# A change to a kernel

A Trainium2 kernel in raw Bass for eight cores. Each change is traced through the code before it is run; then its result is given, and at the end why.

## The inputs

From the reference program:

~~~python
kernel_name = 'mk_adaln_attn_ffn_d1_seqx_r8_202c52'
~~~

The reference program's inputs, by name, type and shape, before any split over the cores:

~~~text
x: float32 [32, 32, 256]
cond_2048: float32 [32, 256]
L0_cond_W_emb: float32 [256, 512]
L0_cond_b_emb: float32 [512]
L0_cond_g_norm: float32 [256]
L0_cond_W_qkv: float32 [256, 768]
L0_cond_g_q: float32 [16]
L0_cond_g_k: float32 [16]
L0_cond_W_out: float32 [256, 256]
L0_attn_w_qkv: float32 [768, 256]
L0_attn_b_qkv: float32 [768]
L0_attn_w_out: float32 [256, 256]
L0_attn_b_out: float32 [256]
L0_cond2_ada_w: float32 [256, 1536]
L0_cond2_ada_b: float32 [1536]
L0_cond2_qkv_w: float32 [256, 6144]
L0_cond2_qkv_b: float32 [6144]
L0_cond2_out_w: float32 [2048, 256]
L0_cond2_out_b: float32 [256]
L0_cond2_ffn_w1: float32 [256, 1024]
L0_cond2_ffn_b1: float32 [1024]
L0_cond2_ffn_w2: float32 [1024, 256]
L0_cond2_ffn_b2: float32 [256]
L0_ffn_w_gate_up: float32 [1408, 256]
L0_ffn_w_down: float32 [256, 704]
L0_ffn_norm_weight: float32 [256]
~~~

## The kernel

This version passes the check below. Parts that the changes do not touch are left out, as marked.

~~~python
from contextlib import ExitStack
import numpy as np
import concourse.bass as bass
from concourse import mybir
F32 = mybir.dt.float32
BF16 = mybir.dt.bfloat16
ALU = mybir.AluOpType
ACT = mybir.ActivationFunctionType
AX = mybir.AxisListType
CORES = 8
P = 128
NB, T, D = 32, 32, 256
B = NB // CORES
N = B * T
KD = D // P
H = 16
HD = D // H
QUAD = 32
NQ = P // QUAD
DH = 128
HG = 4
NG = H // HG
FF = 1024
KF = FF // P
F = 704
FH = F // 2
KB = (F + P - 1) // P
# ... lines 28 to 38 stand in the diff
        at[name] = (first, first + n)
# ... lines 40 to 52 stand in the diff
    with ExitStack() as ctx:
        def sb(name, shape, dt=F32):
            return ctx.enter_context(nc.sbuf_tensor(name, shape, dt))
        sems = {}
        def sem(name):
# ... lines 58 to 83 stand in the diff
        bk2 = sb("bk2", [P, 2, KD])
        mod = sb("mod", [P, 6 * D])
        shift1, scale1, gate1, shift2, scale2, gate2 = (mod[:, i * D:(i + 1) * D] for i in range(6))
        xsq, xn = sb("xsq", [P, KD, N]), sb("xn", [P, KD, N])
        rstd0 = sb("rstd0", [P, N])
        qk, sq = sb("qk", [P, 2 * D]), sb("sq", [P, 2 * D])
        hr = sb("hr", [P, 2 * H])
# ... lines 91 to 95 left out
        on, oT = sb("on", [P, B, HG * HD]), sb("oT", [P, KD, N])
        x1 = sb("x1", [P, D])
        xg = sb("xg", [P, D])
        stats, mv, rstd = sb("stats", [P, 6]), sb("mv", [P, 2]), sb("rstd", [P, 2])
        xm, xmod, xmT = sb("xm", [P, D]), sb("xmod", [P, D]), sb("xmT", [P, KD, N])
        qh, kh = [sb(f"qh{j}", [P, HG, N]) for j in range(2)], [sb(f"kh{j}", [P, HG, N]) for j in range(2)]
        vh, aT = [sb(f"vh{j}", [P, HG * DH]) for j in range(2)], [sb(f"aT{j}", [P, HG, N]) for j in range(2)]
        hsc, hpr, hpT = sb("hsc", [P, HG, T]), sb("hpr", [P, HG, T]), sb("hpT", [P, HG, N])
        hm, hi = sb("hm", [P, HG]), sb("hi", [P, HG])
# ... lines 105 to 117 stand in the diff
        qkv1_room = w_qkv1[:, :, :].rearrange("p k n -> p (k n)")
        sizes_room = [qkv1_room.bitcast(BF16)[:, 0:2 * F], qkv1_room.bitcast(BF16)[:, 2 * F:4 * F],
# ... lines 120 to 126 left out
        def bank(n, *shape, cols=512):
            t = ps[:, n, 0:cols]
            if len(shape) == 2:
                t = t.rearrange("p (a b) -> p a b", a=shape[0])
# ... lines 131 to 138 stand in the diff
        o_ps = bank(1, cols=HG * B * VW)
        o_by = bank(1, HG, B, VW, cols=HG * B * VW)
        oT_ps = bank(3, B, 2, T, cols=B * 2 * T)
        y2_ps = bank(0, cols=D)
# ... lines 143 to 155 stand in the diff
        hf_ps, y4_ps = [bank(HF_BANKS[m % 6], cols=N) for m in range(KF)], bank(4, cols=D)
        xqT_ps = bank(5, cols=KD * N // 2).bitcast(BF16)
# ... lines 158 to 160 left out
        down_ps = bank(7, cols=D)
        def by_seq(t):
# ... lines 163 to 196 stand in the diff
        @block.gpsimd
        def _(pool):
            G = nc.gpsimd
            G.memset(warm[:, :], 0.0).then_inc(sem("warm_set"), 1)
# ... lines 201 to 207 stand in the diff
            for l in range(2):
# ... lines 209 to 221 stand in the diff
            pool.wait_ge(sem("gate1_b"), 1)
            pool.wait_ge(sem("x1_made"), 1)
            G.tensor_tensor(xg[:, :], xg[:, :], x1[:, :], ALU.add).then_inc(sem("xg_biased"), 1)
            G.memset(hq[:, F:KB * P], 0.0).then_inc(sem("zeros_set"), 1)
            G.tensor_tensor(xc[:, :], gate2, ffn_b2, ALU.mult).then_inc(sem("gate2_b"), 1)
            pool.wait_ge(sem("gate2_b"), 1)
            pool.wait_ge(sem("xg_made"), 1)
            G.tensor_tensor(xc[:, :], xc[:, :], xg[:, :], ALU.add).then_inc(sem("xc_biased"), 1)
        @block.tensor
        def _(pe):
            mm, tr = nc.tensor.matmul, nc.tensor.transpose
            def accumulate(dst, pairs):
                for k, (w, m) in enumerate(pairs):
                    last = mm(dst, w, m, start=(k == 0), stop=(k == len(pairs) - 1))
                return last
            def keep_warm(n, b):
# ... lines 238 to 266 stand in the diff
                rr, cols, dst = FOLD[j]
                accumulate(dst, [(w1out[:, k, rr * P:(rr + 1) * P], w_qkv2[:, k, cols]) for k in range(KD)]
                           ).then_inc(sem("fold_made"), 1)
            def scores(l):
                for half in range(2):
                    for b in range(B):
                        for k in range(KD):
                            for g in range(half * NQ // 2, (half + 1) * NQ // 2):
                                pair, seq = slice(g * QUAD, (g + 1) * QUAD), slice(b * T, (b + 1) * T)
# ... lines 276 to 279 left out
            def head_out(l):
# ... lines 281 to 303 left out
                if l == 1:
# ... lines 305 to 320 stand in the diff
            pe.wait_ge(sem("kT_kept1"), 2)
            scores(1)
# ... lines 323 to 329 stand in the diff
            head_out(1)
# ... lines 331 to 339 left out
            accumulate(v_ps[1], [(oT[:, r, :], w_fold[:, r, 2 * D:3 * D]) for r in range(KD)]).then_inc(sem("v_made2"), 1)
# ... lines 341 to 357 stand in the diff
                    last = accumulate(dst[:, h * N:(h + 1) * N],
                                      [(w_qkv[g][:, k, c, h * DH:(h + 1) * DH], xmT[:, k, :]) for k in range(KD)])
                last.then_inc(sem(made), 1)
            def project_qk(g):
# ... lines 362 to 364 left out
                    pe.wait_ge(sem("qh_kept"), g - 1)
# ... lines 366 to 371 stand in the diff
                    pe.wait_ge(sem("vh_kept"), g)
                else:
                    pe.wait_ge(sem("mod_kept"), 2)
                accumulate(vh_ps, [(xmT[:, k, :], w_qkv[g][:, k, 2, :]) for k in range(KD)]).then_inc(sem("vh_made"), 1)
            def head_scores(g):
                pe.wait_ge(sem("kh_kept"), g + 1)
# ... lines 378 to 385 stand in the diff
                        last = mm(hsc_ps[seq, h * T:(h + 1) * T], qh[g % 2][:, h, seq], kh[g % 2][:, h, seq],
# ... lines 387 to 398 left out
            def project_out(g):
                loaded(pe, "in_w_out")
                pe.wait_ge(sem("aT_kept"), g + 1)
                for h in range(HG):
# ... lines 403 to 405 left out
                    last = mm(y3_ps, aT[g % 2][:, h, :], w_out[:, n, :], start=(n == 0), stop=(n == H - 1))
                if g == NG - 1:
# ... lines 408 to 422 stand in the diff
                attend(g - 1)
# ... lines 424 to 431 left out
            project_out(NG - 1)
# ... lines 433 to 445 stand in the diff
            last.then_inc(sem("y4_made"), 1)
            keep_warm(14, 7)
# ... lines 448 to 457 left out
            pe.wait_ge(sem("zeros_set"), 2)
# ... lines 459 to 463 left out
            for k in range(KB):
                if k % HB == 0:
                    pe.wait_ge(sem("hqT_kept"), k // HB + 1)
                last = mm(down_ps, hqT[:, k, :], wdnq[:, k, :], start=(k == 0), stop=(k == KB - 1))
            last.then_inc(sem("down_made"), 1)
# ... lines 469 to 474 stand in the diff
                act.wait_ge(sem(f"{made}_ln"), 1)
                f(dst, dst, ACT.Exp, scale=-0.5).then_inc(sem(made), 1)
            act.wait_ge(sem("eps_set"), 2)
            loaded(act, "in_pack1")
            f(xsq[:, :, :], xT, ACT.Square).then_inc(sem("xsq_made"), 1)
            def fill_values(l):
                act.wait_ge(sem(f"v_made{l}"), 1)
                act.wait_ge(sem("vblk_zeroed"), 2)
                for b in range(B):
                    seq = slice(b * T, (b + 1) * T)
                    last = f(vblk[l - 1][seq, :, b, 0:HD], heads(v_ps[l - 1][seq, :]), ACT.Copy)
# ... lines 486 to 495 stand in the diff
            def keep_fold(j):
# ... lines 497 to 505 stand in the diff
                for j in range(2):
# ... lines 507 to 514 left out
                last = f(qT[:, k, :], q2T_ps[k], ACT.Identity, bias=b_qk2[:, k:k + 1])
# ... lines 516 to 530 stand in the diff
                    act.wait_ge(sem("hscores"), g - 1)
# ... lines 532 to 541 left out
            def head_exp(g):
                act.wait_ge(sem("hshifted"), g + 1)
# ... lines 544 to 569 left out
            f(rg[:, FH:F], rg[:, FH:F], ACT.Square).then_inc(sem("relu_squared"), 1)
        @block.vector
        def _(dve):
            V = nc.vector
            at = {}
            def mark(name, step):
                at[name] = at["steps"] = at.get("steps", 0) + 1
            loaded(dve, "in_pack1")
            mark("gqk_made", V.tensor_tensor(kscale[:, 2:3], gq, gk, ALU.mult).then_inc(sem("vector_steps"), 1))
            V.tensor_scalar(bk2[:, 0, :], b_qk2[:, KD:2 * KD], even, None, ALU.mult)
            mark("bk2_made", V.tensor_scalar(bk2[:, 1, :], b_qk2[:, KD:2 * KD], odd, None, ALU.mult).then_inc(sem("vector_steps"), 1))
            dve.wait_ge(sem("vector_steps"), at["gqk_made"])
# ... lines 582 to 587 stand in the diff
                                                          ).then_inc(sem("vector_steps"), 1))
# ... lines 589 to 608 stand in the diff
# ... lines 609 to 611 left out
            def softmax(l):
# ... lines 613 to 616 left out
                for j in range(2):
                    hs = slice(j * H // 2, (j + 1) * H // 2)
                    dve.wait_ge(sem(f"scores{l}"), j + 1)
                    mark(f"max{l}", V.tensor_reduce(hmax[:, hs], s[:, j * HALF:(j + 1) * HALF], AX.X, ALU.max).then_inc(sem("vector_steps"), 1))
                    dve.wait_ge(sem("vector_steps"), at[f"max{l}"])
# ... lines 622 to 624 left out
                for j in range(2):
                    hs = slice(j * H // 2, (j + 1) * H // 2)
# ... lines 627 to 631 left out
                mark(f"rinv_made{l}", V.reciprocal(rinv[:, :].rearrange("p (t b) -> p t b", b=B), o_by[:, :, :, HD]).then_inc(sem("vector_steps"), 1))
                dve.wait_ge(sem("vector_steps"), at[f"rinv_made{l}"])
# ... lines 634 to 646 left out
            dve.wait_ge(sem("vector_steps"), at["bk2_made"])
            dve.wait_ge(sem("k2T_made"), 1)
            for e in range(2):
                V.scalar_tensor_tensor(kT2[:, :, :, e, :].rearrange("p k b t -> p (k b) t"),
                                       k2T_ps.rearrange("p k (b t) -> p (k b) t", t=T), (even, odd)[e],
                                       bk2[:, e, :].unsqueeze(2).broadcast_to([P, KD, N]),
                                       ALU.mult, ALU.add).then_inc(sem("kT_kept2"), 1)
# ... lines 654 to 658 left out
            mark("scales_made", V.tensor_scalar(scale1, scale1, 1.0, None, ALU.add).then_inc(sem("vector_steps"), 1))
            dve.wait_ge(sem("oT_made2"), 1)
# ... lines 661 to 669 stand in the diff
                dve.wait_ge(sem("vector_steps"), at[f"stats{n}"])
                V.bn_aggr(mv[:, :], stats[:, :]).then_inc(sem(f"mv{n}"), 1)
                dve.wait_ge(sem(f"mv{n}"), 1)
                mark(f"xm{n}", V.scalar_tensor_tensor(xm[:, :], src, mv[:, 0:1], scale, ALU.subtract, ALU.mult).then_inc(sem("vector_steps"), 1))
                dve.wait_ge(sem("vector_steps"), at[f"xm{n}"])
# ... lines 675 to 677 left out
            dve.wait_ge(sem("vector_steps"), at["scales_made"])
# ... lines 679 to 681 left out
            dve.wait_ge(sem("mod_kept"), NA - 1)
            mark("scales_made", V.tensor_scalar(scale2, scale2, 1.0, None, ALU.add).then_inc(sem("vector_steps"), 1))
            def keep_q(g):
                loaded(dve, "in_pack3")
                dve.wait_ge(sem("qh_made"), g + 1)
                if g >= 2:
                    dve.wait_ge(sem("hscores"), g - 1)
                V.tensor_tensor(qh[g % 2][:, :, :], qh_ps[g % 2].rearrange("p (h n) -> p h n", n=N),
                                qkv_b[:, g * HG:(g + 1) * HG].unsqueeze(2).broadcast_to([P, HG, N]), ALU.add
# ... lines 691 to 710 stand in the diff
                else:
                    dve.wait_ge(sem("zeros_set"), 1)
                for b in range(B):
                    seq = slice(b * T, (b + 1) * T)
                    last = V.transpose(hpT[seq, :, seq], hpr[seq, :, :])
                last.then_inc(sem("hpT_made"), 1)
            def keep_a(g):
                parts = 2 if g == NG - 1 else 1
                n = HG // parts
                for j in range(parts):
                    dve.wait_ge(sem("aT_made"), g + 1 + j)
                    hs, first = slice(j * n, (j + 1) * n), 2 * H + g * HG + j * n
# ... lines 723 to 726 left out
            def units():
                dve.wait_ge(sem("wsum_spread"), 1)
                for j, (_, _, n) in enumerate(WEIGHTS):
                    V.tensor_scalar(wstat[:, j:j + 1], wsum_ps[:, j:j + 1], 1.0 / n, 1e-5, ALU.mult, ALU.max
                                    ).then_inc(sem("wmean_made"), 1)
                dve.wait_ge(sem("wmean_made"), 2)
                mark("wscale_made", V.reciprocal(wstat[:, 2:4], wstat[:, 0:2]).then_inc(sem("vector_steps"), 1))
                mark("wstep_made", V.tensor_scalar(wstat[:, 4:6], wstat[:, 0:2], 1.0 / 127.0, None, ALU.mult).then_inc(sem("vector_steps"), 1))
                dve.wait_ge(sem("vector_steps"), at["wscale_made"])
            PIECES = [(wgu[:, 0, :], wguq[:, 0, :], 0), (wgu[:, 1, :], wguq[:, 1, :], 0), (wdn[:, :, :], wdnq, 1)]
            def quantise(piece, step):
# ... lines 738 to 740 left out
                                                              ).then_inc(sem("vector_steps"), 1))
                if step == 1:
                    dve.wait_ge(sem("vector_steps"), at[f"w_rounded{piece}"])
                    mark(f"w_capped{piece}", V.tensor_scalar(wq, w, ROUND, 1.0, ALU.subtract, ALU.min
                                                             ).then_inc(sem("vector_steps"), 1))
# ... lines 746 to 753 stand in the diff
# ... lines 754 to 761 left out
            def gated(y_ps, made, gate, base, ready, dst, name):
                dve.wait_ge(sem(made), 1)
                mark(f"{name}_gated", V.tensor_tensor(y_gated[:, :], y_ps, gate, ALU.mult).then_inc(sem("vector_steps"), 1))
                dve.wait_ge(sem("vector_steps"), at[f"{name}_gated"])
                dve.wait_ge(sem(ready), 1)
                V.tensor_tensor(dst[:, :], y_gated[:, :], base, ALU.add).then_inc(sem(f"{name}_made"), 1)
            dve.wait_ge(sem("vector_steps"), at["scales_made"])
# ... lines 769 to 780 left out
            dve.wait_ge(sem("vector_steps"), at["z_made"])
            mark("zmax_made", V.tensor_reduce(col[S_ZMAX], z[:, :], AX.X, ALU.max, apply_absolute_value=True).then_inc(sem("vector_steps"), 1))
            dve.wait_ge(sem("vector_steps"), at["zmax_made"])
            dve.wait_ge(sem("rstd3_made"), 1)
            mark("xmax_made", V.tensor_scalar(col[S_MAX], col[S_ZMAX], col[S_RSTD], 1e-5, ALU.mult, ALU.max).then_inc(sem("vector_steps"), 1))
            dve.wait_ge(sem("vector_steps"), at["xmax_made"])
            mark("xinv_made", V.reciprocal(col[S_F], col[S_MAX]).then_inc(sem("vector_steps"), 1))
            dve.wait_ge(sem("vector_steps"), at["xinv_made"])
            mark("xf_made", V.tensor_scalar(col[S_F], col[S_F], col[S_RSTD], 127.0, ALU.mult, ALU.mult).then_inc(sem("vector_steps"), 1))
            dve.wait_ge(sem("vector_steps"), at["xf_made"])
            mark("x_rounded", V.tensor_scalar(z[:, :], z[:, :], col[S_F], ROUND, ALU.mult, ALU.add).then_inc(sem("vector_steps"), 1))
            dve.wait_ge(sem("vector_steps"), at["x_rounded"])
            V.tensor_scalar(xq[:, :], z[:, :], ROUND, 127.0, ALU.subtract, ALU.min).then_inc(sem("xq_made"), 1)
            dve.wait_ge(sem("vector_steps"), at["wstep_made"])
            mark("xstep_made", V.tensor_scalar(col[S_STEP], col[S_MAX], wstat[:, 4:5], None, ALU.mult).then_inc(sem("vector_steps"), 1))
            dve.wait_ge(sem("vector_steps"), at["xstep_made"])
# ... lines 797 to 799 left out
            dve.wait_ge(sem("vector_steps"), at["xstep3_made"])
            first, second = slice(0, FH), slice(FH, F)
# ... lines 802 to 804 left out
            dve.wait_ge(sem("vector_steps"), at["up_gated"])
# ... lines 806 to 811 left out
                dve.wait_ge(sem("vector_steps"), at[f"hid_made{j}"])
                mark(f"hmax_made{j}", V.tensor_reduce(hmax2[:, j:j + 1], hid[:, half], AX.X, ALU.max, apply_absolute_value=True).then_inc(sem("vector_steps"), 1))
            dve.wait_ge(sem("vector_steps"), at["hmax_made1"])
            mark("hcap_made", V.tensor_scalar(col[S_MAX], hmax2[:, 0:1], hmax2[:, 1:2], 1e-5, ALU.max, ALU.max).then_inc(sem("vector_steps"), 1))
            dve.wait_ge(sem("vector_steps"), at["hcap_made"])
            mark("hinv_made", V.reciprocal(col[S_F], col[S_MAX]).then_inc(sem("vector_steps"), 1))
            dve.wait_ge(sem("vector_steps"), at["hinv_made"])
            mark("hf_scale", V.tensor_scalar(col[S_F], col[S_F], 127.0, None, ALU.mult).then_inc(sem("vector_steps"), 1))
            dve.wait_ge(sem("vector_steps"), at["hf_scale"])
# ... lines 821 to 823 left out
                                                      ).then_inc(sem("vector_steps"), 1))
            for j, (first, end, _, _) in enumerate(HALVES):
                dve.wait_ge(sem("vector_steps"), at[f"h_rounded{j}"])
                V.tensor_scalar(hq[:, first:end], hid[:, first:end], ROUND, 127.0, ALU.subtract, ALU.min).then_inc(sem("hq_made"), 1)
            mark("hstep_made", V.tensor_scalar(col[S_STEP], col[S_MAX], wstat[:, 5:6], None, ALU.mult).then_inc(sem("vector_steps"), 1))
            for j, (_, _, first, end) in enumerate(HALVES):
                dve.wait_ge(sem("hqT_made"), j + 1)
                V.tensor_scalar(hqT[:, first:end, :], hqT_ps[j], -128.0, None, ALU.max).then_inc(sem("hqT_kept"), 1)
            dve.wait_ge(sem("vector_steps"), at["hstep_made"])
            dve.wait_ge(sem("down_made"), 1)
            V.scalar_tensor_tensor(res[:, :], down_ps, col[S_STEP], x1[:, :], ALU.mult, ALU.add).then_inc(sem("result"), 1)
def layout(inputs):
    i = {n: np.asarray(v) for n, v in inputs.items()}
    def rows_first(w):
        return w.reshape(-1, P, w.shape[-1]).transpose(1, 0, 2)
    def column(v):
        return v.reshape(-1, P).T
    def small_heads(w):
# ... lines 842 to 861 stand in the diff
        x = i["x"][c * B:(c + 1) * B].reshape(N, D)
# ... lines 863 to 877 stand in the diff
# ... lines 878 to 888 left out
~~~

## The check

Each version is built for the chip and then run in the instruction-level simulator with its race detector on. The run must end, and the outputs must be finite and agree with the reference within bounds. A version can fail by a data race, a semaphore race, a deadlock, NaN or inf, wrong values, a read of memory that it has not written, or a refusal by the build. The simulator fills memory that was never written with NaN and refuses most reads of bytes that still belong to an earlier tile.

## Change 1, to the kernel above

~~~diff
--- before.py
+++ after.py
@@ -28,11 +28,12 @@
 ROUND = 12582912.0
 NEG = -1e30
 VW = HD + 1
-PACK1 = {"xT": KD * N, "b_emb": 2 * KD, "g_norm": KD, "gq": 1, "gk": 1, "even": 1, "odd": 1,
+PACK1 = {"xT": KD * N, "cond": KD * B, "b_emb": 2 * KD, "g_norm": KD, "gq": 1, "gk": 1, "even": 1, "odd": 1,
          "b_qk2": 2 * KD, "b_v2": KD}
-PACK2 = {"ident": P, "causal": P, "w1out": KD * D, "identp": KD * D}
 ROWS = {"ada_b": 6 * D, "b_out": D, "out_b": D, "ffn_b2": D, "norm_w": D}
-PACK3 = {"x": D, "qkv_b": 3 * H, "ffn_b1": KF}
+PACK3 = {"qkv_b": 3 * H, "ffn_b1": KF}
+ADA = 512
+NA = 6 * D // ADA
 def columns(pack):
     at, first = {}, 0
     for name, n in pack.items():
@@ -40,13 +41,12 @@
         first += n
     return at, first
 AT1, N1 = columns(PACK1)
-AT2, N2 = columns(PACK2)
 ATR, NR = columns(ROWS)
 AT3, N3 = columns(PACK3)
 SHAPES = {
-    "pack1": (P, N1), "pack2": (P, N2), "pack3": (P, N3), "rows": (1, NR),
-    "w_emb": (P, KD, 2 * D), "w_qkv1": (P, KD, 3 * D), "w_qkv2": (P, KD, 3 * D), "w_out2": (P, KD, D),
-    "cond_rep": (P, KD, N), "ada_w": (P, KD, 6 * D), "w_gate_up": (P, KD, 2 * F), "w_down": (P, KB, D),
+    "pack1": (P, N1), "pack3": (P, N3), "rows": (P, NR),
+    "w_emb": (2, P, KD, D), "w_qkv1": (KD, P, 3 * D), "w1out": (P, KD, D), "w_qkv2": (P, KD, 3 * D), "w_out2": (P, KD, D),
+    "ada_w": (NA, P, KD, ADA), "w_gate_up": (P, KD, 2 * F), "w_down": (P, KB, D),
     "w_qkv": (NG, P, KD, 3, HG * DH), "w_out": (P, H, D), "w_ff1": (P, KD, FF), "w_ff2": (P, KF, D),
 }
 def build(nc, a, out):
@@ -58,26 +58,26 @@
             if name not in sems:
                 sems[name] = ctx.enter_context(nc.semaphore(name))
             return sems[name]
-        pack1, pack2, pack3 = sb("pack1", [P, N1]), sb("pack2", [P, N2]), sb("pack3", [P, N3])
+        pack1, pack3 = sb("pack1", [P, N1]), sb("pack3", [P, N3])
         rows = sb("rows", [P, NR])
         def part(tile, at, name, k=None):
             t = tile[:, at[name][0]:at[name][1]]
             return t if k is None else t.rearrange("p (k n) -> p k n", k=k)
-        xT = part(pack1, AT1, "xT", KD)
+        xT, cond = part(pack1, AT1, "xT", KD), part(pack1, AT1, "cond", KD)
         b_emb, g_norm, gq, gk = (part(pack1, AT1, n) for n in ("b_emb", "g_norm", "gq", "gk"))
         even, odd, b_qk2, b_v2 = (part(pack1, AT1, n) for n in ("even", "odd", "b_qk2", "b_v2"))
-        ident, causal = (part(pack2, AT2, n) for n in ("ident", "causal"))
-        w1out, identp = part(pack2, AT2, "w1out", KD), part(pack2, AT2, "identp", KD)
         ada_b, b_out, out_b, ffn_b2, norm_w = (part(rows, ATR, n) for n in ("ada_b", "b_out", "out_b", "ffn_b2", "norm_w"))
-        x, qkv_b, ffn_b1 = (part(pack3, AT3, n) for n in ("x", "qkv_b", "ffn_b1"))
-        w_emb, w_qkv1, w_qkv2 = sb("w_emb", [P, KD, 2 * D]), sb("w_qkv1", [P, KD, 3 * D]), sb("w_qkv2", [P, KD, 3 * D])
-        w_out2, cond_rep, ada_w = sb("w_out2", [P, KD, D]), sb("cond_rep", [P, KD, N]), sb("ada_w", [P, KD, 6 * D])
+        qkv_b, ffn_b1 = (part(pack3, AT3, n) for n in ("qkv_b", "ffn_b1"))
+        w_emb, w_qkv1, w_qkv2 = sb("w_emb", [P, 2, KD, D]), sb("w_qkv1", [P, KD, 3 * D]), sb("w_qkv2", [P, KD, 3 * D])
+        w1out = sb("w1out", [P, KD, D])
+        w_out2, cond_rep, ada_w = sb("w_out2", [P, KD, D]), sb("cond_rep", [P, KD, N]), sb("ada_w", [P, NA, KD, ADA])
         wgu, wdn = sb("wgu", [P, KD, 2 * F]), sb("wdn", [P, KB, D])
         w_qkv = [sb(f"w_qkv_g{g}", [P, KD, 3, HG * DH]) for g in range(NG)]
         w_out, w_ff1, w_ff2 = sb("w_out", [P, H, D]), sb("w_ff1", [P, KD, FF]), sb("w_ff2", [P, KF, D])
         ones = sb("ones", [P, P])
         warm = sb("warm", [P, P], BF16)
         eps5, eps6 = sb("eps5", [P, 1]), sb("eps6", [P, 1])
+        ident = sb("ident", [P, P])
         identb, causalb = sb("identb", [P, P], BF16), sb("causalb", [P, P], BF16)
         b_scale = sb("b_scale", [P, KD])
         kscale = sb("kscale", [P, 3])
@@ -105,13 +105,13 @@
         w_fold = w_qkv1
         hT = w_qkv1[:, :, :].rearrange("p k n -> p (k n)")[:, 0:KF * N].rearrange("p (k n) -> p k n", k=KF)
         xc = sb("xc", [P, D])
-        emb_room = w_emb[:, :, :].rearrange("p k n -> p (k n)")
+        emb_room = w_emb[:, :, :, :].rearrange("p c k n -> p (c k n)")
         z, squares, res, y_gated = (emb_room[:, j * D:(j + 1) * D] for j in range(4))
         nw = sb("nw", [P, D])
         q8 = sb("q8", [P, 8])
         hmax2 = sb("hmax2", [P, 2])
         xq, xqT = sb("xq", [P, D], BF16), sb("xqT", [P, KD, N], BF16)
-        ada_room = ada_w[:, :, :].rearrange("p k n -> p (k n)").bitcast(BF16)
+        ada_room = ada_w[:, :, :, :].rearrange("p c k n -> p (c k n)").bitcast(BF16)
         wguq = ada_room[:, 0:KD * 2 * F].rearrange("p (k n) -> p k n", k=KD)
         wdnq = ada_room[:, KD * 2 * F:KD * 2 * F + KB * D].rearrange("p (k n) -> p k n", k=KB)
         wsum, wstat = sb("wsum", [P, 3]), sb("wstat", [P, 6])
@@ -131,8 +131,8 @@
             if len(shape) == 3:
                 t = t.rearrange("p (a b c) -> p a b c", a=shape[0], b=shape[1])
             return t
-        ss_ps, mod_ps = bank(0, cols=N), [bank(1, KD, N, cols=KD * N), bank(5, KD, N, cols=KD * N)]
-        qk_ps, v_ps = bank(2), [bank(3, cols=D), bank(0, cols=D)]
+        ss_ps, mod_ps = bank(0, cols=N), [bank(1, KD, B, cols=KD * B), bank(5, KD, B, cols=KD * B)]
+        k_ps, q_ps, v_ps = bank(2, cols=D), bank(6, cols=D), [bank(3, cols=D), bank(0, cols=D)]
         qkT_ps = [bank(1, KD, N, cols=KD * N), bank(0, KD, N, cols=KD * N)]
         q2T_ps, k2T_ps = [bank(3, cols=N), bank(2, cols=N)], bank(1, KD, N, cols=KD * N)
         sc_ps = ps[:, 4:8, 0:P]
@@ -143,13 +143,11 @@
         K_COLS, Q_COLS, V_COLS = slice(D, 2 * D), slice(0, D), slice(2 * D, 3 * D)
         FOLD = [(0, K_COLS, bank(4, cols=D)), (1, K_COLS, bank(2, cols=D)), (0, Q_COLS, bank(0, cols=D)),
                 (1, Q_COLS, bank(2, cols=D)), (0, V_COLS, bank(2, cols=D)), (1, V_COLS, bank(0, cols=D))]
-        ADA = 512
-        NA = 6 * D // ADA
         ada_ps = [bank(2), bank(2), bank(5)]
         xmT_ps = {1: bank(4, cols=D), 2: bank(5, cols=D)}
         kh_ps, qh_ps = [bank(0), bank(2)], [bank(1), bank(3)]
         vh_ps, hsc_ps, aT_ps, y3_ps = bank(5), bank(6, cols=P), bank(7), bank(4, cols=D)
-        wsum_ps = bank(6, cols=2)
+        wsum_ps = bank(3, cols=2)
         def aT_by(g, h):
             return ps[:, 0 if g == NG - 1 and h >= HG // 2 else 7, h * N:(h + 1) * N]
         HF_BANKS = (0, 1, 2, 3, 6, 7)
@@ -163,34 +161,39 @@
             return t.rearrange("p k (b t) -> p k b t", t=T)
         def heads(t, d=HD):
             return t.rearrange("p (h d) -> p h d", d=d)
+        first_loads = [
+            ("in_w_scale", w_emb[:, 0, :, :], a["w_emb"][0]),
+            ("in_w_qkv1_k0", w_qkv1[:, 0, :], a["w_qkv1"][0]),
+        ]
         loads = [
-            ("in_pack1", [(pack1[:, :], a["pack1"])]),
-            ("in_w_scale", [(cond_rep[:, :, :], a["cond_rep"]), (w_emb[:, :, 0:D], a["w_emb"][:, :, 0:D])]),
-            ("in_w_shift", [(w_emb[:, :, D:2 * D], a["w_emb"][:, :, D:2 * D])]),
-            ("in_w_qkv1", [(w_qkv1[:, :, :], a["w_qkv1"])]),
-            ("in_pack2", [(pack2[:, :], a["pack2"])]),
-            ("in_w_qkv2", [(w_qkv2[:, :, :], a["w_qkv2"])]),
-            ("in_ada", [(ada_w[:, :, :], a["ada_w"])]),
-            ("in_rows", [(rows[:, :], a["rows"].broadcast_to([P, NR]))]),
-            ("in_w_ffn", [(wgu[:, :, :], a["w_gate_up"]), (wdn[:, :, :], a["w_down"])]),
-            ("in_w_out2", [(w_out2[:, :, :], a["w_out2"])]),
-            ("in_pack3", [(pack3[:, :], a["pack3"])]),
-            ("in_w_qkv_g0", [(w_qkv[0][:, :, :, :], a["w_qkv"][0])]),
-            ("in_w_qkv_g1", [(w_qkv[1][:, :, :, :], a["w_qkv"][1])]),
-            ("in_w_out", [(w_out[:, :, :], a["w_out"])]),
-            ("in_w_qkv_g2", [(w_qkv[2][:, :, :, :], a["w_qkv"][2])]),
-            ("in_w_qkv_g3", [(w_qkv[3][:, :, :, :], a["w_qkv"][3])]),
-            ("in_w_ff", [(w_ff1[:, :, :], a["w_ff1"]), (w_ff2[:, :, :], a["w_ff2"])]),
+            ("in_pack1", pack1[:, :], a["pack1"]),
+            ("in_w_shift", w_emb[:, 1, :, :], a["w_emb"][1]),
+            ("in_w_qkv1_k1", w_qkv1[:, 1, :], a["w_qkv1"][1]),
+            ("in_w1out", w1out[:, :, :], a["w1out"]),
+            ("in_w_qkv2", w_qkv2[:, :, :], a["w_qkv2"]),
+            ("in_ada0", ada_w[:, 0, :, :], a["ada_w"][0]),
+            ("in_w_out2", w_out2[:, :, :], a["w_out2"]),
+            ("in_rows", rows[:, :], a["rows"]),
+            ("in_pack3", pack3[:, :], a["pack3"]),
+            ("in_ada1", ada_w[:, 1, :, :], a["ada_w"][1]),
+            ("in_ada2", ada_w[:, 2, :, :], a["ada_w"][2]),
+            ("in_wgu", wgu[:, :, :], a["w_gate_up"]),
+            ("in_w_qkv_g0", w_qkv[0][:, :, :, :], a["w_qkv"][0]),
+            ("in_wdn", wdn[:, :, :], a["w_down"]),
+            ("in_w_qkv_g1", w_qkv[1][:, :, :, :], a["w_qkv"][1]),
+            ("in_w_out", w_out[:, :, :], a["w_out"]),
+            ("in_w_qkv_g2", w_qkv[2][:, :, :, :], a["w_qkv"][2]),
+            ("in_w_qkv_g3", w_qkv[3][:, :, :, :], a["w_qkv"][3]),
+            ("in_w_ff1", w_ff1[:, :, :], a["w_ff1"]),
+            ("in_w_ff2", w_ff2[:, :, :], a["w_ff2"]),
         ]
-        LOADED = {name: 16 * len(parts) for name, parts in loads}
         def loaded(engine, name):
-            engine.wait_ge(sem(name), LOADED[name])
+            engine.wait_ge(sem(name), 16)
         block = ctx.enter_context(nc.Block())
         @block.sync
         def _(sp):
-            for name, parts in loads:
-                for dst, src in parts:
-                    sp.dma_start(dst, src).then_inc(sem(name), 16)
+            for name, dst, src in loads:
+                sp.dma_start(dst, src).then_inc(sem(name), 16)
             sp.wait_ge(sem("result"), 1)
             sp.dma_start(out, res[:, :]).then_inc(sem("stored"), 16)
             sp.wait_ge(sem("stored"), 16)
@@ -201,7 +204,21 @@
             G.memset(eps6[:, :], 1e-6).then_inc(sem("eps_set"), 1)
             G.memset(eps5[:, :], 1e-5).then_inc(sem("eps_set"), 1)
             G.memset(ones[:, :], 1.0).then_inc(sem("ones_set"), 1)
-            G.memset(hpT[:, :, :], 0.0).then_inc(sem("zeros_set"), 1)
+            pool.wait_ge(sem("ones_set"), 1)
+            G.affine_select(ident[:, :], ones[:, :], pattern=[[-1, P]], compare_op=ALU.is_equal, fill=0.0,
+                            base=0, channel_multiplier=1).then_inc(sem("ident_made"), 1)
+            pool.wait_ge(sem("ident_made"), 1)
+            G.tensor_copy(identb[:, :], ident[:, :]).then_inc(sem("masks_made"), 1)
+            G.memset(causalb[:, :], 0.0).then_inc(sem("causal_zeroed"), 1)
+            pool.wait_ge(sem("causal_zeroed"), 1)
+            for b in range(B):
+                seq = slice(b * T, (b + 1) * T)
+                G.affine_select(causalb[seq, :], causalb[seq, :], pattern=[[0, P // T], [-1, T]], compare_op=ALU.is_ge, fill=NEG,
+                                base=0, channel_multiplier=1).then_inc(sem("masks_made"), 1)
+                pool.wait_ge(sem("masks_made"), 2 + b)
+            loaded(pool, "in_pack1")
+            G.tensor_copy(cond_rep[:, :, :].rearrange("p k (b t) -> p (k b) t", t=T),
+                          cond.rearrange("p k b -> p (k b)").unsqueeze(2).broadcast_to([P, KD * B, T])).then_inc(sem("cond_spread"), 1)
             for l in range(2):
                 G.memset(vblk[l][:, :, :, :], 0.0).then_inc(sem("vblk_zeroed"), 1)
             pool.wait_ge(sem("vblk_zeroed"), 2)
@@ -209,13 +226,14 @@
                 for b in range(B):
                     G.memset(vblk[l][b * T:(b + 1) * T, :, b, HD:VW], 1.0).then_inc(sem("vblk_set"), 1)
                     pool.wait_ge(sem("vblk_set"), l * B + b + 1)
-            loaded(pool, "in_pack2")
-            G.tensor_tensor(w1out, w1out, identp, ALU.add).then_inc(sem("w1out_made"), 1)
-            G.tensor_copy(identb[:, :], ident).then_inc(sem("masks_made"), 1)
-            G.tensor_copy(causalb[:, :], causal).then_inc(sem("masks_made"), 1)
+            loaded(pool, "in_w1out")
+            for k in range(KD):
+                for r in range(KD):
+                    own = w1out[:, k, r * P:(r + 1) * P].rearrange("p (e t d) -> p e t d", e=2, t=HG)[:, :, KD * k:KD * (k + 1), :]
+                    unit = ident[:, :].rearrange("p (t e r d) -> p r e t d", t=KD, e=2, r=2)[:, r]
+                    G.tensor_tensor(own, own, unit, ALU.add).then_inc(sem("w1out_made"), 1)
+            G.memset(hpT[:, :, :], 0.0).then_inc(sem("zeros_set"), 1)
             loaded(pool, "in_rows")
-            loaded(pool, "in_pack3")
-            G.tensor_tensor(x, x, b_out, ALU.add).then_inc(sem("x_biased"), 1)
             G.tensor_scalar(nw[:, :], norm_w, 1.0, None, ALU.mult).then_inc(sem("nw_kept"), 1)
             pool.wait_ge(sem("mod_kept"), NA)
             G.tensor_tensor(xg[:, :], gate1, out_b, ALU.mult).then_inc(sem("gate1_b"), 1)
@@ -238,29 +256,31 @@
                 for _ in range(n):
                     mm(ps[:, b, :], warm[:, :], warm[:, :].unsqueeze(1).broadcast_to([P, 4, P]), start=True, stop=True)
             pe.wait_ge(sem("warm_set"), 1)
-            keep_warm(6, 7)
+            keep_warm(7, 7)
             pe.wait_ge(sem("ones_set"), 1)
             pe.wait_ge(sem("xsq_made"), 1)
             accumulate(ss_ps, [(ones[:, :], xsq[:, k, :]) for k in range(KD)]).then_inc(sem("ss_made"), 1)
-            keep_warm(1, 7)
+            keep_warm(2, 7)
             loaded(pe, "in_pack1")
             for c, name in enumerate(("in_w_scale", "in_w_shift")):
                 loaded(pe, name)
                 for m in range(KD):
-                    first = (c * KD + m) * P
-                    last = accumulate(mod_ps[c][:, m, :], [(w_emb[:, k, first:first + P], cond_rep[:, k, :]) for k in range(KD)])
+                    last = accumulate(mod_ps[c][:, m, :], [(w_emb[:, c, k, m * P:(m + 1) * P], cond[:, k, :]) for k in range(KD)])
                 last.then_inc(sem("mod1_made"), 1)
             keep_warm(3, 7)
-            loaded(pe, "in_w_qkv1")
             for k in range(KD):
+                loaded(pe, f"in_w_qkv1_k{k}")
                 pe.wait_ge(sem("xn_made"), k + 1)
-                last = mm(qk_ps, xn[:, k, :], w_qkv1[:, k, 0:2 * D], start=(k == 0), stop=(k == KD - 1))
+                last = mm(k_ps, xn[:, k, :], w_qkv1[:, k, K_COLS], start=(k == 0), stop=(k == KD - 1))
             last.then_inc(sem("qk_made"), 1)
-            accumulate(v_ps[0], [(xn[:, k, :], w_qkv1[:, k, 2 * D:3 * D]) for k in range(KD)]).then_inc(sem("v_made1"), 1)
+            accumulate(q_ps, [(xn[:, k, :], w_qkv1[:, k, Q_COLS]) for k in range(KD)]).then_inc(sem("qk_made"), 1)
+            accumulate(v_ps[0], [(xn[:, k, :], w_qkv1[:, k, V_COLS]) for k in range(KD)]).then_inc(sem("v_made1"), 1)
             def ada(c, part=0, parts=1):
                 n = ADA // parts
-                first = c * ADA + part * n
-                last = accumulate(ada_ps[c][:, part * n:(part + 1) * n], [(cond_rep[:, k, :], ada_w[:, k, first:first + n]) for k in range(KD)])
+                cols = slice(part * n, (part + 1) * n)
+                loaded(pe, f"in_ada{c}")
+                pe.wait_ge(sem("cond_spread"), 1)
+                last = accumulate(ada_ps[c][:, cols], [(cond_rep[:, k, :], ada_w[:, c, k, cols]) for k in range(KD)])
                 if part == parts - 1:
                     last.then_inc(sem("mod_made"), 1)
             def fold(j):
@@ -305,16 +325,16 @@
                     fold(5)
                 else:
                     ada(2, 1, 2)
-            loaded(pe, "in_pack2")
             keep_warm(2, 7)
-            loaded(pe, "in_w_qkv2")
-            pe.wait_ge(sem("w1out_made"), 1)
-            fold(0)
+            pe.wait_ge(sem("ident_made"), 1)
             for n, c in enumerate((1, 0)):
                 pe.wait_ge(sem("qkn_made"), n + 1)
                 for k in range(KD):
-                    last = tr(qkT_ps[c][:, k, :], qk[:, (c * KD + k) * P:(c * KD + k + 1) * P], ident)
+                    last = tr(qkT_ps[c][:, k, :], qk[:, (c * KD + k) * P:(c * KD + k + 1) * P], ident[:, :])
                 last.then_inc(sem("qkT_made"), 1)
+            loaded(pe, "in_w_qkv2")
+            pe.wait_ge(sem("w1out_made"), KD * KD)
+            fold(0)
             fold(1)
             pe.wait_ge(sem("fold_kept"), 1)
             pe.wait_ge(sem("qT_kept1"), 1)
@@ -323,7 +343,7 @@
             fold(2)
             pe.wait_ge(sem("fold_kept"), 2)
             fold(3)
-            pe.wait_ge(sem("masks_made"), 2)
+            pe.wait_ge(sem("masks_made"), 1 + B)
             pe.wait_ge(sem("shifted1"), 2)
             for g in range(NQ):
                 mm(sc_ps[:, g, :], identb[:, :], causalb[:, :], start=True, stop=False)
@@ -341,17 +361,20 @@
             pe.wait_ge(sem("qT_kept2"), 1)
             pe.wait_ge(sem("kT_kept2"), 2)
             scores(2)
-            loaded(pe, "in_ada")
             ada(0)
             keep_warm(1, 3)
             head_out(2)
+            for k in range(KD):
+                mm(y2_ps[:, k * P:(k + 1) * P], xT[:, k, :], ident[:, :], start=(k == 0), stop=False)
             loaded(pe, "in_w_out2")
             pe.wait_ge(sem("oT_kept2"), 1)
-            accumulate(y2_ps, [(oT[:, r, :], w_out2[:, r, :]) for r in range(KD)]).then_inc(sem("y2_made"), 1)
+            for r in range(KD):
+                last = mm(y2_ps, oT[:, r, :], w_out2[:, r, :], start=False, stop=(r == KD - 1))
+            last.then_inc(sem("y2_made"), 1)
             def feature_major(n):
                 pe.wait_ge(sem(f"xmod_made{n}"), 1)
                 for k in range(KD):
-                    last = tr(xmT_ps[n][:, k * N:(k + 1) * N], xmod[:, k * P:(k + 1) * P], ident)
+                    last = tr(xmT_ps[n][:, k * N:(k + 1) * N], xmod[:, k * P:(k + 1) * P], ident[:, :])
                 last.then_inc(sem(f"xmT_made{n}"), 1)
             def project(g, c, dst, made):
                 for h in range(HG):
@@ -366,6 +389,8 @@
                 elif g == 1:
                     pe.wait_ge(sem("mod_kept"), NA)
                 project(g, 1, kh_ps[g % 2], "kh_made")
+                if g == 1:
+                    pe.wait_ge(sem("wmean_made"), 2)
                 project(g, 0, qh_ps[g % 2], "qh_made")
             def project_v(g):
                 if g:
@@ -378,8 +403,6 @@
                 pe.wait_ge(sem("qh_kept"), g + 1)
                 if g:
                     pe.wait_ge(sem("hshifted"), g)
-                else:
-                    pe.wait_ge(sem("wmean_made"), 2)
                 for h in range(HG):
                     for b in range(B):
                         seq = slice(b * T, (b + 1) * T)
@@ -408,15 +431,17 @@
                     last.then_inc(sem("y3_made"), 1)
             pe.wait_ge(sem("mod_kept"), 1)
             ada(1)
-            pe.wait_ge(sem("wsum_made"), 3)
-            mm(wsum_ps[:, 0:1], ones[:, :], wsum[:, 0:1], start=True, stop=False)
-            mm(wsum_ps[:, 0:1], ones[:, :], wsum[:, 1:2], start=False, stop=True)
-            mm(wsum_ps[:, 1:2], ones[:, :], wsum[:, 2:3], start=True, stop=True).then_inc(sem("wsum_spread"), 1)
+            def sizes_spread():
+                pe.wait_ge(sem("wsum_made"), 3)
+                mm(wsum_ps[:, 0:1], ones[:, :], wsum[:, 0:1], start=True, stop=False)
+                mm(wsum_ps[:, 0:1], ones[:, :], wsum[:, 1:2], start=False, stop=True)
+                mm(wsum_ps[:, 1:2], ones[:, :], wsum[:, 2:3], start=True, stop=True).then_inc(sem("wsum_spread"), 1)
             feature_major(1)
             keep_warm(2, 7)
             pe.wait_ge(sem("xmT_kept1"), 1)
             project_qk(0)
             project_v(0)
+            sizes_spread()
             head_scores(0)
             for g in range(1, NG):
                 project_qk(g)
@@ -433,13 +458,14 @@
             keep_warm(10, 7)
             feature_major(2)
             keep_warm(2, 7)
-            loaded(pe, "in_w_ff")
+            loaded(pe, "in_w_ff1")
             pe.wait_ge(sem("xmT_kept2"), 1)
             for m in range(KF):
                 if m >= len(HF_BANKS):
                     pe.wait_ge(sem("hT_kept"), m - len(HF_BANKS) + 1)
                 accumulate(hf_ps[m], [(w_ff1[:, k, m * P:(m + 1) * P], xmT[:, k, :]) for k in range(KD)]
                            ).then_inc(sem("hf_made"), 1)
+            loaded(pe, "in_w_ff2")
             for m in range(KF):
                 pe.wait_ge(sem("hT_kept"), m + 1)
                 last = mm(y4_ps, hT[:, m, :], w_ff2[:, m, :], start=(m == 0), stop=(m == KF - 1))
@@ -469,6 +495,8 @@
         @block.scalar
         def _(act):
             f = nc.scalar.activation
+            for name, dst, src in first_loads:
+                act.dma_start(dst, src).then_inc(sem(name), 16)
             nc.scalar.preload_act_table_set("natural_log_exp_and_others")
             def inverse_root(dst, src, n, eps, made):
                 f(dst, src, ACT.Ln, bias=eps[:, :], scale=1.0 / n).then_inc(sem(f"{made}_ln"), 1)
@@ -486,10 +514,9 @@
                 last.then_inc(sem(f"vblk_made{l}"), 1)
             act.wait_ge(sem("ss_made"), 1)
             inverse_root(rstd0[:, :], ss_ps, D, eps6, "rstd0_made")
-            act.wait_ge(sem("qk_made"), 1)
-            KQ = (slice(D, 2 * D), slice(0, D))
-            for cols in KQ:
-                f(sq[:, cols], qk_ps[:, cols], ACT.Square).then_inc(sem("qk_squared"), 1)
+            for n, (cols, src) in enumerate(((K_COLS, k_ps), (Q_COLS, q_ps))):
+                act.wait_ge(sem("qk_made"), n + 1)
+                f(sq[:, cols], src, ACT.Square).then_inc(sem("qk_squared"), 1)
             for n, cols in enumerate((slice(H, 2 * H), slice(0, H))):
                 act.wait_ge(sem("hss_made"), n + 1)
                 inverse_root(hr[:, cols], hr[:, cols], HD, eps6, f"hr_made{n}")
@@ -497,9 +524,9 @@
                 rr, cols, src = FOLD[j]
                 act.wait_ge(sem("fold_made"), j + 1)
                 f(w_fold[:, rr, cols], src, ACT.Copy).then_inc(sem("fold_kept"), 1)
-            keep_fold(0)
             act.wait_ge(sem("qkT_made"), 2)
             f(qT[:, :, :], qkT_ps[0], ACT.Copy).then_inc(sem("qT_kept1"), 1)
+            keep_fold(0)
             fill_values(1)
             keep_fold(1)
             def exponentials(l, scale):
@@ -516,15 +543,19 @@
             last.then_inc(sem("qT_kept2"), 1)
             fill_values(2)
             exponentials(2, HD ** -0.5)
-            loaded(act, "in_w_ffn")
-            for j, w in enumerate((wgu[:, 0, :], wgu[:, 1, :], wdn[:, :, :])):
+            def weight_size(j, w):
                 f(sizes_room[j], w, ACT.Abs, accum_out=wsum[:, j:j + 1]).then_inc(sem("wsum_made"), 1)
+            loaded(act, "in_wgu")
+            for k in range(KD):
+                weight_size(k, wgu[:, k, :])
             def keep_xmT(n):
                 act.wait_ge(sem(f"xmT_made{n}"), 1)
                 f(xmT[:, :, :].rearrange("p k n -> p (k n)"), xmT_ps[n], ACT.Copy).then_inc(sem(f"xmT_kept{n}"), 1)
             act.wait_ge(sem("mv1"), 1)
             inverse_root(rstd[:, 0:1], mv[:, 1:2], 1, eps6, "rstd1_made")
             keep_xmT(1)
+            loaded(act, "in_wdn")
+            weight_size(KD, wdn[:, :, :])
             def keep_k(g):
                 loaded(act, "in_pack3")
                 if g >= 2:
@@ -582,6 +613,10 @@
             V.tensor_scalar(kscale[:, 0:1], kscale[:, 2:3], even, HD ** -0.5, ALU.mult, ALU.mult)
             V.tensor_scalar(kscale[:, 1:2], kscale[:, 2:3], odd, HD ** -0.5, ALU.mult, ALU.mult).then_inc(sem("kscale_made"), 1)
             mark("b_scale_made", V.tensor_scalar(b_scale[:, :], b_emb[:, 0:KD], 1.0, None, ALU.add).then_inc(sem("vector_steps"), 1))
+            def spread(t):
+                return t.unsqueeze(2).broadcast_to([P, B, T])
+            def by_token(t):
+                return t.rearrange("p (b t) -> p b t", t=T)
             dve.wait_ge(sem("rstd0_made"), 1)
             for k in range(KD):
                 mark(f"xn_rms{k}", V.scalar_tensor_tensor(xn[:, k, :], xT[:, k, :], g_norm[:, k:k + 1], rstd0[:, :], ALU.mult, ALU.mult
@@ -589,20 +624,20 @@
             dve.wait_ge(sem("mod1_made"), 1)
             for k in range(KD):
                 dve.wait_ge(sem("vector_steps"), at[f"xn_rms{k}"])
-                mark(f"xn_scaled{k}", V.scalar_tensor_tensor(xn[:, k, :], mod_ps[0][:, k, :], b_scale[:, k:k + 1], xn[:, k, :], ALU.add, ALU.mult
+                mark(f"xn_scaled{k}", V.scalar_tensor_tensor(by_token(xn[:, k, :]), spread(mod_ps[0][:, k, :]), b_scale[:, k:k + 1], by_token(xn[:, k, :]), ALU.add, ALU.mult
                                                              ).then_inc(sem("vector_steps"), 1))
             dve.wait_ge(sem("mod1_made"), 2)
             for k in range(KD):
                 dve.wait_ge(sem("vector_steps"), at[f"xn_scaled{k}"])
-                V.scalar_tensor_tensor(xn[:, k, :], mod_ps[1][:, k, :], b_emb[:, KD + k:KD + k + 1], xn[:, k, :], ALU.add, ALU.add
+                V.scalar_tensor_tensor(by_token(xn[:, k, :]), spread(mod_ps[1][:, k, :]), b_emb[:, KD + k:KD + k + 1], by_token(xn[:, k, :]), ALU.add, ALU.add
                                        ).then_inc(sem("xn_made"), 1)
-            KQ = ((slice(D, 2 * D), slice(H, 2 * H)), (slice(0, D), slice(0, H)))
-            for n, (cols, hs) in enumerate(KQ):
+            KQ = ((K_COLS, slice(H, 2 * H), k_ps), (Q_COLS, slice(0, H), q_ps))
+            for n, (cols, hs, _) in enumerate(KQ):
                 dve.wait_ge(sem("qk_squared"), n + 1)
                 V.tensor_reduce(hr[:, hs], heads(sq[:, cols]), AX.X, ALU.add).then_inc(sem("hss_made"), 1)
-            for n, (cols, hs) in enumerate(KQ):
+            for n, (cols, hs, src) in enumerate(KQ):
                 dve.wait_ge(sem(f"hr_made{n}"), 1)
-                V.tensor_tensor(heads(qk[:, cols]), heads(qk_ps[:, cols]), hr[:, hs].unsqueeze(2).broadcast_to([P, H, HD]), ALU.mult
+                V.tensor_tensor(heads(qk[:, cols]), heads(src), hr[:, hs].unsqueeze(2).broadcast_to([P, H, HD]), ALU.mult
                                 ).then_inc(sem("qkn_made"), 1)
             dve.wait_ge(sem("kscale_made"), 1)
             dve.wait_ge(sem("qkT_made"), 1)
@@ -661,9 +696,9 @@
             for r in range(KD):
                 last = V.tensor_scalar(oT_by(r), oT_ps[:, :, r, :], b_v2[:, r:r + 1], None, ALU.add)
             last.then_inc(sem("oT_kept2"), 1)
+            loaded(dve, "in_rows")
             dve.wait_ge(sem("y2_made"), 1)
-            dve.wait_ge(sem("x_biased"), 1)
-            V.tensor_tensor(x1[:, :], y2_ps, x, ALU.add).then_inc(sem("x1_made"), 1)
+            V.tensor_tensor(x1[:, :], y2_ps, b_out, ALU.add).then_inc(sem("x1_made"), 1)
             def layer_norm(n, src, ready, scale, shift):
                 dve.wait_ge(sem(ready), 1)
                 mark(f"stats{n}", V.bn_stats(stats[:, :], src).then_inc(sem("vector_steps"), 1))
@@ -691,20 +726,20 @@
                                 ).then_inc(sem("qh_kept"), 1)
             def soft_heads(g):
                 s = hsc_ps.rearrange("p (h t) -> p h t", t=T)
-                def spread(t):
+                def by_head(t):
                     return t[:, :].unsqueeze(2).broadcast_to([P, HG, T])
                 dve.wait_ge(sem("hscores"), g + 1)
                 mark("hmax", V.tensor_reduce(hm[:, :], s, AX.X, ALU.max).then_inc(sem("vector_steps"), 1))
                 dve.wait_ge(sem("vector_steps"), at["hmax"])
                 if g:
                     dve.wait_ge(sem("hexp"), g)
-                V.tensor_tensor(hsc[:, :, :], s, spread(hm), ALU.subtract).then_inc(sem("hshifted"), 1)
+                V.tensor_tensor(hsc[:, :, :], s, by_head(hm), ALU.subtract).then_inc(sem("hshifted"), 1)
                 dve.wait_ge(sem("hexp"), g + 1)
                 mark("hsum", V.tensor_reduce(hi[:, :], hpr[:, :, :], AX.X, ALU.add).then_inc(sem("vector_steps"), 1))
                 dve.wait_ge(sem("vector_steps"), at["hsum"])
                 mark("hinv", V.reciprocal(hi[:, :], hi[:, :]).then_inc(sem("vector_steps"), 1))
                 dve.wait_ge(sem("vector_steps"), at["hinv"])
-                mark("hprob", V.tensor_tensor(hpr[:, :, :], hpr[:, :, :], spread(hi), ALU.mult).then_inc(sem("vector_steps"), 1))
+                mark("hprob", V.tensor_tensor(hpr[:, :, :], hpr[:, :, :], by_head(hi), ALU.mult).then_inc(sem("vector_steps"), 1))
                 dve.wait_ge(sem("vector_steps"), at["hprob"])
                 if g:
                     dve.wait_ge(sem("aT_made"), g)
@@ -746,8 +781,8 @@
                 if step == 2:
                     dve.wait_ge(sem("vector_steps"), at[f"w_capped{piece}"])
                     V.tensor_scalar(wq, wq, -1.0, None, ALU.max).then_inc(sem("wq_made"), 1)
+            keep_q(0)
             units()
-            keep_q(0)
             soft_heads(0)
             for g in range(1, NG):
                 if g < NG - 1:
@@ -842,20 +877,21 @@
         return w.reshape(HG, 2, 2, HD, -1).transpose(1, 0, 3, 2, 4).reshape(P, KD, -1)
     def outputs_first(w):
         return rows_first(small_heads(w).transpose(2, 1, 0).reshape(D, D)).reshape(P, -1)
-    eye, parity = np.eye(P, dtype=np.float32), (np.arange(P) // HD % 2).astype(np.float32)
-    causal = np.where(np.arange(T)[:, None] >= np.arange(T)[None, :], 0.0, NEG).astype(np.float32)
+    parity = (np.arange(P) // HD % 2).astype(np.float32)
     w2 = i["L0_attn_w_qkv"].T
     b2 = i["L0_attn_b_qkv"]
     w_down = np.concatenate([i["L0_ffn_w_down"].T, np.zeros((KB * P - F, D), np.float32)])
     shared = {
-        "rows": np.concatenate([i["L0_cond2_ada_b"], i["L0_attn_b_out"], i["L0_cond2_out_b"], i["L0_cond2_ffn_b2"],
-                                i["L0_ffn_norm_weight"]])[None],
-        "w_emb": rows_first(i["L0_cond_W_emb"]), "w_qkv1": rows_first(i["L0_cond_W_qkv"]), "w_qkv2": rows_first(w2),
-        "w_out2": small_heads(i["L0_attn_w_out"].T), "ada_w": rows_first(i["L0_cond2_ada_w"]),
+        "rows": np.tile(np.concatenate([i["L0_cond2_ada_b"], i["L0_attn_b_out"], i["L0_cond2_out_b"], i["L0_cond2_ffn_b2"],
+                                        i["L0_ffn_norm_weight"]]), (P, 1)),
+        "w_emb": i["L0_cond_W_emb"].reshape(KD, P, 2, D).transpose(2, 1, 0, 3), "w_qkv1": i["L0_cond_W_qkv"].reshape(KD, P, 3 * D),
+        "w1out": outputs_first(i["L0_cond_W_out"]).reshape(P, KD, D), "w_qkv2": rows_first(w2),
+        "w_out2": small_heads(i["L0_attn_w_out"].T), "ada_w": i["L0_cond2_ada_w"].reshape(KD, P, NA, ADA).transpose(2, 1, 0, 3),
         "w_gate_up": rows_first(i["L0_ffn_w_gate_up"].T), "w_down": rows_first(w_down),
         "w_qkv": i["L0_cond2_qkv_w"].reshape(KD, P, 3, NG, HG * DH).transpose(3, 1, 0, 2, 4),
         "w_out": rows_first(i["L0_cond2_out_w"]), "w_ff1": rows_first(i["L0_cond2_ffn_w1"]),
         "w_ff2": rows_first(i["L0_cond2_ffn_w2"]),
+        "pack3": np.concatenate([column(i["L0_cond2_qkv_b"]), column(i["L0_cond2_ffn_b1"])], 1),
     }
     maps = []
     for c in range(CORES):
@@ -863,15 +899,10 @@
         cond = i["cond_2048"][c * B:(c + 1) * B]
         own = {
             "pack1": np.concatenate([
-                rows_first(x.T).reshape(P, -1), column(i["L0_cond_b_emb"]),
+                rows_first(x.T).reshape(P, -1), rows_first(cond.T).reshape(P, -1), column(i["L0_cond_b_emb"]),
                 column(i["L0_cond_g_norm"]), np.tile(i["L0_cond_g_q"], P // HD)[:, None],
                 np.tile(i["L0_cond_g_k"], P // HD)[:, None], (1 - parity)[:, None], parity[:, None],
                 column(b2[:2 * D]), small_heads(b2[2 * D:, None])[:, :, 0]], 1),
-            "pack2": np.concatenate([
-                eye, np.tile(causal, (B, P // T)), outputs_first(i["L0_cond_W_out"]),
-                outputs_first(np.eye(D, dtype=np.float32))], 1),
-            "pack3": np.concatenate([x, column(i["L0_cond2_qkv_b"]), column(i["L0_cond2_ffn_b1"])], 1),
-            "cond_rep": rows_first(np.repeat(cond, T, axis=0).T),
         }
         maps.append({n: np.ascontiguousarray(v) for n, v in {**shared, **own}.items()})
         shared = {n: maps[0][n] for n in shared}
~~~

### Trace

1. The hunks in order:
- Constants: `cond` joins pack1. pack2 and the host `x` go. `ADA` and `NA` become global. `rows` is full height; `w_emb`, `w_qkv1` and `ada_w` are reshaped.
- Tiles: `ident`, `w1out`; `w_emb` and `ada_w` become 4-D, and their room views follow.
- PSUM: `mod_ps` shrinks to KD×B, `qk_ps` splits into `k_ps` (bank 2) and `q_ps` (bank 6), `wsum_ps` moves from bank 6 to bank 3.
- Loads: one DMA per semaphore, two of them on the scalar queue.
- Pool: builds `ident`, `identb`, `causalb`, `cond_rep`, and adds the identity to `w1out`.
- PE: k/q split, fold(0) moved, x added through PE into bank 0, `sizes_spread` moved, ff loads split.
- ACT: squares, keep_fold(0) and weight sizes reordered.
- DVE: broadcast modulation, `b_out` added directly, `keep_q(0)` before `units()`.
- Host layout follows.

2. Loads. Each name has one `dma_start` with 16, and `loaded` waits for 16. The old two-part names (`in_w_scale`, `in_w_ffn`, `in_w_ff`) are split or reduced to one part. `a["w_emb"][0]` is [128,2,256] into `w_emb[:, 0, :, :]`; `a["w_qkv1"][1]` is [128,768] into `w_qkv1[:, 1, :]`. Host: `reshape(KD, P, 2, D).transpose(2, 1, 0, 3)` gives (2,P,KD,D), and ada gives (3,P,2,512). Shapes agree. A stale name in an omitted line would hang, but every stale name printed is replaced.

3. `ident`: is its source ready? `pool.wait_ge(sem("ones_set"), 1)` precedes it. The affine value is p − j, kept where zero: ones on the diagonal. `identb` waits for `ident_made`. The Trainium skill's GPSIMD page says consecutive Pool instructions do not order the Q7 cores against each other; here a semaphore wait stands between every dependent pair, including the `causalb` memset and its selects.

4. `causalb`: for b=0, partitions 0–31, pattern counts 4 and 32, value p − t, kept when ≥ 0, else NEG. b=3 takes partitions 96–127. The old mask was `np.tile(causal, (B, P // T))`, the same block per sequence. This matches if the channel index counts from the operand's first partition; the per-b slicing with `base=0` is written for that. A flat row of 128 against pattern 4×32 agrees in element count; the Trainium skill does not state the builder's test. Counter: identb 1, then 2, 3, 4, 5; PE waits for `1 + B` = 5.

5. `w1out`: does the sliced add equal the old `identp`? A head row index is hg·64 + a·32 + b·16 + d. `outputs_first` puts (a,hg,d) on the column inside block b. Row k·128 + p gives hg = 2k + t and p = t·64 + a·32 + b·16 + d. `own` selects e=a, t from 2k to 2k+1 in block r=b; `unit` reads ident column t·64 + e·32 + r·16 + d. For k=1, r=1, e=0, t=0, d=3: p = 19, and ident column 19 is one. Both are [128,2,2,16]. Four increments meet `KD * KD` = 4.

6. `cond_rep`: Pool waits for pack1, then expands [P,8] by 32. The first reader, `ada`, waits for `cond_spread`. PE's `cond[:, k, :]` has 4 columns, after `loaded(pe, "in_pack1")`. DVE's `spread` broadcasts [P,4] to [P,4,32] and `by_token` views xn alike; one input is in PSUM, the other in SBUF.

7. k/q split. `k_ps` completes after both k halves are loaded and `xn_made` 1 and 2; `qk_made` goes 1, then 2 after q. ACT waits n+1 in that order. Bank 2 is next written by fold(1), after PE has waited `qkn_made` 2, so DVE's reads of both banks are over. Bank 6 is next written by sc_ps, also after that wait. Banks 0 and 1 for the transposes held `ss_ps` and `mod_ps[0]`, consumed before `xn_made`.

8. fold(0) moved: could it and ACT's keep_fold(0) block each other? PE needs `qkn_made`, transposes, then `w1out_made` 4, fold(0), fold(1), and then `fold_kept` 1. ACT waits `qkT_made` 2, copies qT, then waits `fold_made` 1. No cycle. keep_fold(0) overwrites `w_qkv1[:, 0, K_COLS]`; its last readers are the earlier PE projections, and matmuls complete in order. Bank 4 is read before scores(1) because PE waits `fold_kept` 1.

9. x through PE. `mm(y2_ps[:, 0:128], xT[:,0,:], ident, start=True)` clears bank 0's written bits; k=1 with start False finds clear bits and overwrites columns 128–255; both `oT` products add over all 256. xT.T @ ident is x by token. Does bank 0 still have a reader? `v_ps[1]` is read by ACT in `fill_values(2)`, which precedes `exponentials(2)` on ACT; `head_out(2)` consumes the filled values and exponentials, though its wait lines are left out. FOLD banks were copied before the folded weights were used. `ident_made` and pack1 were awaited by PE earlier.

10. DVE then computes `y2_ps + b_out` after `loaded(dve, "in_rows")`. `rows` is host-tiled to 128 rows. Dropping `x_biased` removes its only printed reader with it.

11. Weight sizes: `wsum_ps` in bank 3. Earlier contents are `oT_ps`, read before `oT_kept2`, which PE awaited. `sizes_spread` follows `project_v(0)`. The next printed bank 3 writer is `qh_ps[1]`, and `if g == 1: pe.wait_ge(sem("wmean_made"), 2)` sits before that projection. Both DVE reads increment `wmean_made`, so the move closes.

12. Is there a cycle around `units()`? DVE does keep_q(0) (needs qh from PE), then waits `wsum_spread`. PE reaches `sizes_spread` after project_v(0), whose `mod_kept` 2 is already awaited by DVE before keep_q(0). ACT finishes `wsum_made` 3 after keep_xmT(1) and `in_wdn`, without waiting on DVE's units. PE's head_scores(0) needs keep_k(0) and keep_q(0), both reachable. No cycle.

13. The third scratch view of `sizes_room` is left out; its Abs write now comes later than before on ACT. Its first two views lie in `w_qkv1`, dead after `v_made2`. The quantiser's writes over `ada_w` come after `wsum_spread`, behind all ada matmuls on PE.

14. `zeros_set`: the hpT memset is still first, the hq memset second. DVE's wait of 1 and PE's wait of 2 hold. SBUF shrinks: pack2's 1280 words go while `ident` and `w1out` return 640.

15. Weighing: no fault is shown. The riskiest new access is the identity product into bank 0 before `oT_kept2`, ordered by `head_out(2)` on PE; next is bank 3 for `wsum_ps`, closed by the `wmean_made` wait at g == 1. Remaining doubt lies with the affine_select operands and the omitted waits. The forecast is a pass.

Verdict before the run: it passes the check (chance of passing: 80 in 100).

### Result

The version passed the check. It also gave the right result on a Trainium2 chip.

## Why change 1 passed

A near version failed with a data race:

~~~text
RaceCondition: Serialization hazard (Pool instruction with Q7 core 0 reading SBUF partitions 32-47 then Pool instruction with Q7 core 2 reading SBUF partitions 32-47): the earlier instruction is Pool instruction #14 and engine Pool is only synchronized with Pool instructions through #12 when the current instruction issues; two Q7 cores both reading, or both writing, the same 16 SBUF partitions at the same time can corrupt data and hang the Pool engine (seen on trn2 hardware). Make the Pool engine wait for the earlier instruction's completion before it issues the current one.
Earlier instruction:
[cut]
~~~

From that version to this one:

~~~diff
--- before.py
+++ after.py
@@ -216,4 +216,5 @@
                 G.affine_select(causalb[seq, :], causalb[seq, :], pattern=[[0, P // T], [-1, T]], compare_op=ALU.is_ge, fill=NEG,
                                 base=0, channel_multiplier=1).then_inc(sem("masks_made"), 1)
+                pool.wait_ge(sem("masks_made"), 2 + b)
             loaded(pool, "in_pack1")
             G.tensor_copy(cond_rep[:, :, :].rearrange("p k (b t) -> p (k b) t", t=T),
~~~

The place that could most easily have broken is the new mask loop on Pool. `G.affine_select(causalb[seq, :], causalb[seq, :], ...)` covers only 32 partitions, beginning at `b * T`. Pool counts its cores from an operand's start partition, so for b = 1 core 0 reads partitions 32-47. The next full-height reader in program order is the `cond_rep` `tensor_copy`. It starts at partition 0 and has core 2 read 32-47.

The two instructions share no bytes, so no data dependence orders them. `loaded(pool, "in_pack1")` waits only for a DMA.

The rule comes from the message: two Q7 cores both reading, or both writing, the same 16 partitions at once is a hazard, so Pool must wait for the earlier instruction. The skill page on GPSIMD says consecutive Pool instructions are no barrier between cores.

The line that holds it is `pool.wait_ge(sem("masks_made"), 2 + b)`. `identb` gives 1 and the selects give 2 to 5, so the last wait, for 5, needs all of them complete. The near version differs only by this line. Its message names Pool instruction #14 with synchronization through #12. Only the b = 1 select has core 0 read 32-47, so #14 is that select, and #12 fits the `causalb` memset two instructions earlier, the last one that Pool had waited for. The part of the message that names the instructions is cut; the `cond_rep` copy is the first later Pool instruction that has core 2 read 32-47.

The later partial-height `vblk` memsets have their own wait on `vblk_set`.

The trace in hindsight. The forecast was right. The forecast rested on a narrower reason than the real one: step 3 closed Pool with waits "between every dependent pair", but the selects and the `cond_rep` copy are not a dependent pair. Step 4 counted `masks_made` correctly to 5 without using the per-trip wait to order Pool's cores, and step 15 ranked bank 0 and bank 3 as riskiest instead.

The result settles step 4's doubts about the 4×32 pattern and the channel base. Step 9 rested partly on unprinted waits in `head_out`, and step 13 on the unprinted third view of `sizes_room`; the pass shows no fault there.

To carry over. When a change adds Pool instructions on operands that start above partition 0, map each core to its partitions and check that a completion wait separates them from the next Pool instruction that reads, or writes, those partitions with another core, even if no bytes are shared.
